# A change to a kernel

A Trainium2 kernel in Tile for eight cores. Each change is traced through the code before it is run; then its result is given, and at the end why.

## The inputs

From the reference program:

~~~python
kernel_name = 'mk_xattn_ffn_d1_seqx_r4_8d5bec'
~~~

The reference program's inputs, by name, type and shape, before any split over the cores:

~~~text
x: bfloat16 [64, 128, 256]
ctx_768: bfloat16 [64, 128, 192]
L0_xattn_Wq: bfloat16 [256, 1024]
L0_xattn_Wk: bfloat16 [192, 1024]
L0_xattn_Wv: bfloat16 [192, 1024]
L0_xattn_Wo: bfloat16 [1024, 256]
L0_xattn_bo: bfloat16 [256]
L0_xattn_q_down: bfloat16 [256, 32]
L0_xattn_q_up: bfloat16 [32, 1024]
L0_xattn_q_alpha: bfloat16 [1]
L0_xattn_k_down: bfloat16 [192, 32]
L0_xattn_k_up: bfloat16 [32, 1024]
L0_xattn_k_alpha: bfloat16 [1]
L0_xattn_v_down: bfloat16 [192, 32]
L0_xattn_v_up: bfloat16 [32, 1024]
L0_xattn_v_alpha: bfloat16 [1]
L0_xattn_o_down: bfloat16 [1024, 32]
L0_xattn_o_up: bfloat16 [32, 256]
L0_xattn_o_alpha: bfloat16 [1]
L0_xattn_Wk_ipa: bfloat16 [192, 1024]
L0_xattn_Wv_ipa: bfloat16 [192, 1024]
L0_ffn_w1: bfloat16 [1024, 256]
L0_ffn_conv_w: bfloat16 [1024, 1, 3]
L0_ffn_conv_b: bfloat16 [1024]
L0_ffn_w2: bfloat16 [256, 1024]
~~~

## The kernel

This version passes the check below.

~~~python
from contextlib import ExitStack
import concourse.bass as bass
import concourse.tile as tile
from concourse import mybir
from concourse.libnrt import PhysicalAddress
from concourse.kernels.custom_comms.operand import get_peer_info
F32 = mybir.dt.float32
BF = mybir.dt.bfloat16
FP16 = mybir.dt.float16
ALU = mybir.AluOpType
ACTF = mybir.ActivationFunctionType
AX = mybir.AxisListType
ET = mybir.EngineType
MAGIC = 12582912.0
SHIFT = 60.0
PAD = 2.0 ** -34
LIMIT = 1e33
RANKS = 8
NODE = 128
def input_shard_spec():
    s = (("core_a", "core_b", "hbm"), None, None)
    return {"x": s, "ctx_768": s}
def _routes():
    phys_of = {PhysicalAddress.from_phys(p).to_logical(): p for p in range(NODE)}
    return phys_of
class Plan:
    def __init__(self):
        self.steps = {}
    def add(self, name, fn):
        self.steps[name] = fn
    def play(self, order, warm):
        todo = dict(self.steps)
        for name in order.split():
            if name.startswith("+"):
                warm(int(name[1:]))
            else:
                todo.pop(name)()
        assert not todo, todo
ORDER = """
ctx0 ln0 fqa ctxL0 +4 fq11 fq01 fq10 k01 v110 v011 lnz0 v100 k11 v111 fq00 k02 k03 qa0 zT0 k10 v001 qb0 q12 q03 q02 k00 q00 v000 ln1 v101 q10 foa q01
k12 fo0 s1 fo6 w10 s2 x11 fo4 w11 fo2 k13 s0 v010 ws112 q13 lnz1 q11 ws101 ctx1 ws010 zT1 ws102 pv0 ikv0 ws110 ctxL1 ws111 pv1 s3 ws011 ips1 ikv1
ws100 s4 ws002 pv2 t00 ws000 vw0 x10 pv3 vw2 s5 ips0 vw4 pv4 ws012 s6 t01 ws001 vw6 pv5 s7 v211 vwd q22 ipn0 q20 k21 k20 ipt0 v200 k22 q21 ipn1 k23
v210 ipt1 v201 t10 s8 pv6 q23 wo_2 qa1 pv7 s9 ips2 wo_0 qb1 t11 wo0 ipn2 pv8 v311 s10 wo1 c10 v301 k30 q30 c11 k33 pv9 k31 w21 s11 q31 k32 ipt2 t20
s12 pv10 q33 v310 c20 c21 pv11 v300 wo_4 c30 s14 t21 q32 pv12 +1 tr0 s13 ips3 wo2 c31 s15 cv00 pv13 w20 c12 +2 pv14 cv01 tr1 c22 ipn3 pv15 cv02 mxa0
cv10 gd c32 cv03 ipt3 cv11 mx0 tr2 gs t30 tr30 cv12 mxa1 t31 bc0 wo_6 vq0 cv13 c13 cv20 mx1 wo_7 c23 tr31 cv21 c33 mm0_ bc1 cv22 vq1 tr3 mm0 cv23 c14
cv30 mxa2 c24 mx2 mm1_ tr32 cv31 c34 mm1 bc2 +1 tr4 vq2 mxa3 +6 cv40 mx3 tr33 mm2_ cv41 mxa4 mm2 bc3 mx4 vq3 +4 tr34 +1 mm3 bc4 vq4 +5 mm4
"""
SWAPPED = set("""
zT1 w10 w11 k01 q01 v000 v010 t00 t01 q11 k12 v110 t10 q20 k21 k22 v200 t20 t21 k30 k31 q31 k32 k33 v300 v310 t31
""".split())
def kernel(tc, ins, outs):
    nc = tc.nc
    x, ctx = ins["x"], ins["ctx_768"]
    A = {k[len("L0_xattn_"):]: v for k, v in ins.items() if k.startswith("L0_xattn_")}
    w1, conv_w, conv_b, w2 = (ins["L0_ffn_" + n] for n in ("w1", "conv_w", "conv_b", "w2"))
    out_v = outs[0][:, :, :].rearrange("(r b) q d -> q r b d", r=RANKS)
    with (
        tc.tile_pool(name="const", bufs=1) as cp,
        tc.tile_pool(name="small", bufs=3) as sp,
        tc.tile_pool(name="work", bufs=2) as wp,
        tc.tile_pool(name="dram", bufs=1, space=bass.MemoryType.DRAM) as dp,
        tc.tile_pool(name="psA", bufs=2, space=bass.MemoryType.PSUM) as pa,
        tc.tile_pool(name="psB", bufs=4, space=bass.MemoryType.PSUM) as pb,
    ):
        early = ExitStack()
        ep = early.enter_context(tc.tile_pool(name="early", bufs=1))
        def const(shape, dt, name):
            return cp.tile(shape, dt, name=name)
        def scratch(shape, dt, name, tag=None):
            return ep.tile(shape, dt, name=name, tag=tag or name)
        x_sb = const([128, 8, 256], BF, "x_sb")
        c_sb = scratch([128, 8, 192], BF, "c_sb")
        wq_sb = scratch([128, 2, 1024], BF, "wq_sb")
        qd = scratch([128, 2, 32], BF, "qd")
        qu = scratch([32, 1024], BF, "qu")
        alq = const([32, 1], BF, "alq")
        alkv = const([128, 1], BF, "alkv")
        kvd1 = const([128, 128], BF, "kvd1")
        kvd2 = const([64, 128], BF, "kvd2")
        wk1 = const([128, 1024], BF, "wk1")
        wk2 = const([128, 1024], BF, "wk2")
        wv1 = const([128, 1024], BF, "wv1")
        wv2 = const([128, 1024], BF, "wv2")
        wki1 = scratch([128, 1024], BF, "wki1")
        wki2 = scratch([64, 1024], BF, "wki2")
        wvi1 = scratch([128, 1024], BF, "wvi1")
        wvi2 = scratch([64, 1024], BF, "wvi2")
        wo_sb = scratch([128, 8, 256], BF, "wo_sb")
        od = scratch([128, 8, 32], BF, "od")
        ou = scratch([32, 256], BF, "ou")
        alo = const([32, 1], BF, "alo")
        bo_b = const([128, 256], BF, "bo_b")
        w1_sb = scratch([128, 8, 256], BF, "w1_sb")
        w2_sb = scratch([128, 2, 1024], BF, "w2_sb")
        cwb = scratch([128, 8, 128, 3], BF, "cwb")
        cb = const([128, 8], BF, "cb")
        ld = nc.sync.dma_start
        la = nc.scalar.dma_start
        ctx_v = ctx[:, :, :].rearrange("b q d -> q b d")
        x_v = x[:, :, :].rearrange("b q d -> q b d")
        lg = nc.gpsimd.dma_start
        ident = const([128, 128], BF, "ident")
        nc.gpsimd.memset(ident[:], 0.0)
        nc.gpsimd.affine_select(out=ident[:], in_=ident[:], compare_op=ALU.not_equal, fill=1.0,
                                base=0, pattern=[[-1, 128]], channel_multiplier=1)
        ld(out=c_sb[:, 0:4], in_=ctx_v[:, 0:4])
        la(out=x_sb[:, 0:4], in_=x_v[:, 0:4])
        for i, n in enumerate(("k", "v")):
            c0 = 64 + 32 * i
            ld(out=kvd1[:, c0:c0 + 32], in_=A[n + "_down"][0:128, :])
            la(out=kvd2[:, c0:c0 + 32], in_=A[n + "_down"][128:192, :])
        la(out=wk1[:], in_=A["Wk"][0:128, :])
        ld(out=wk2[0:64], in_=A["Wk"][128:192, :])
        ld(out=qd[:], in_=A["q_down"][:, :].rearrange("(k p) r -> p k r", p=128))
        la(out=qu[:], in_=A["q_up"][:, :])
        for i, n in enumerate(("k", "v")):
            c0 = 64 + 32 * i
            lg(out=alkv[c0:c0 + 32, :], in_=A[n + "_alpha"][:].partition_broadcast(32))
        lg(out=alq[:], in_=A["q_alpha"][:].partition_broadcast(32))
        la(out=wk2[64:96], in_=A["k_up"][:, :])
        ld(out=wq_sb[:], in_=A["Wq"][:, :].rearrange("(k p) n -> p k n", p=128))
        ld(out=wv1[:], in_=A["Wv"][0:128, :])
        ld(out=wv2[0:64], in_=A["Wv"][128:192, :])
        lg(out=wv2[96:128], in_=A["v_up"][:, :])
        ld(out=c_sb[:, 4:8], in_=ctx_v[:, 4:8])
        ld(out=x_sb[:, 4:8], in_=x_v[:, 4:8])
        ld(out=w1_sb[:], in_=w1[:, :].rearrange("(j p) d -> p j d", p=128))
        ld(out=wki1[:], in_=A["Wk_ipa"][0:128, :])
        ld(out=wki2[:], in_=A["Wk_ipa"][128:192, :])
        ld(out=wvi1[:], in_=A["Wv_ipa"][0:128, :])
        ld(out=wvi2[:], in_=A["Wv_ipa"][128:192, :])
        ld(out=wo_sb[:], in_=A["Wo"][:, :].rearrange("(t p) n -> p t n", p=128))
        ld(out=od[:], in_=A["o_down"][:, :].rearrange("(t p) r -> p t r", p=128))
        ld(out=ou[:], in_=A["o_up"][:, :])
        ld(out=alo[:], in_=A["o_alpha"][:].partition_broadcast(32))
        ld(out=bo_b[:], in_=A["bo"][:].partition_broadcast(128))
        ld(out=cwb[:].rearrange("p j c k -> p (j c k)"), in_=conv_w[:, :, :].rearrange("h o k -> (h o k)").partition_broadcast(128))
        ld(out=cb[:], in_=conv_b[:].rearrange("(j p) -> p j", p=128))
        ld(out=w2_sb[:], in_=w2[:, :].rearrange("(k p) n -> p k n", p=128))
        ones = const([128, 128], BF, "ones")
        onesf = const([128, 128], F32, "onesf")
        nhalf = const([128, 8], F32, "nhalf")
        nshift = const([128, 1], F32, "nshift")
        warm = const([128, 512], BF, "warm")
        nc.vector.memset(warm[:].bitcast(mybir.dt.uint32), 0)
        def keep_warm(n):
            p = pb.tile([128, 512], F32, name="pwarm", tag="B") if n else None
            for _ in range(n):
                nc.tensor.matmul(p[:], lhsT=warm[:, 0:128], rhs=warm[:], start=True, stop=True)
        nc.vector.memset(kvd1[:, 0:64], 0.0)
        nc.vector.memset(kvd2[:, 0:64], 0.0)
        nc.vector.memset(nhalf[:], -0.5)
        nc.vector.memset(nshift[:], -SHIFT)
        def evac(name, first):
            on_act = (first == "A") != (name in SWAPPED)
            return nc.scalar.copy if on_act else nc.vector.tensor_copy
        zT = const([128, 2, 1024], BF, "zT")
        cT1 = const([128, 8, 128], BF, "cT1")
        cT2 = const([128, 8, 128], BF, "cT2")
        cI1 = const([128, 8, 4], BF, "cI1")
        cI2 = const([64, 8, 4], BF, "cI2")
        V = const([128, 2, 2, 16, 65], BF, "V")
        Kbd = const([128, 8, 8, 8], BF, "Kbd")
        Vb = const([128, 8, 8, 8], BF, "Vb")
        VW = const([128, 4, 256], BF, "VW")
        PiT = const([128, 8, 128], BF, "PiT")
        x1 = const([128, 8, 256], F32, "x1")
        xqT = const([128, 2, 8, 130], BF, "xqT")
        res = const([128, 8, 256], BF, "res")
        ril = const([128, 8, 2, 2, 4], F32, "ril")
        vw_d = dp.tile([8, 8, 8, 256], BF, name="vw_d")
        nc.vector.memset(cT1[:, :, 124:128], 0.0)
        nc.vector.memset(cT2[0:64, :, 124:128], 0.0)
        nc.vector.memset(wk2[96:128], 0.0)
        nc.vector.memset(wv2[64:96], 0.0)
        vone = V[:, :, :, :, 64:65].rearrange("p s b h o -> p (s b) (h o)")
        nc.gpsimd.memset(vone, 1.0)
        nc.gpsimd.affine_select(out=vone, in_=vone, compare_op=ALU.is_ge, fill=PAD, base=123,
                                pattern=[[0, 4], [0, 16]], channel_multiplier=-1)
        nc.gpsimd.memset(Kbd[:].bitcast(mybir.dt.uint32), 0)
        nc.gpsimd.memset(Vb[:].bitcast(mybir.dt.uint32), 0)
        nc.gpsimd.memset(PiT[:].bitcast(mybir.dt.uint32), 0)
        nc.gpsimd.memset(xqT[:, :, :, 0:1], 0.0)
        nc.gpsimd.memset(xqT[:, :, :, 129:130], 0.0)
        nc.gpsimd.memset(ones[:], 1.0)
        nc.gpsimd.memset(onesf[:], 1.0)
        st1 = const([128, 8, 6], F32, "st1")
        mv1 = const([128, 8, 2], F32, "mv1")
        ve1 = const([128, 8], F32, "ve1")
        rs1 = const([128, 8], F32, "rs1")
        def ln1(g):
            bs = range(4 * g, 4 * g + 4)
            sl = slice(4 * g, 4 * g + 4)
            for b in bs:
                nc.vector.bn_stats(out=st1[:, b], in_=x_sb[:, b])
                nc.vector.bn_aggr(out=mv1[:, b], in_=st1[:, b])
            nc.vector.tensor_scalar_add(ve1[:, sl], mv1[:, sl, 1], 1e-5)
            nc.gpsimd.tensor_tensor(out=rs1[:, sl], in0=ve1[:, sl], in1=nhalf[:, sl], op=ALU.pow)
        zs = {}
        def ln1z(g):
            bs = range(4 * g, 4 * g + 4)
            z = wp.tile([128, 4, 256], BF, name="z")
            for i, b in enumerate(bs):
                nc.vector.tensor_scalar(out=z[:, i], in0=x_sb[:, b], scalar1=mv1[:, b, 0:1],
                                        scalar2=rs1[:, b:b + 1], op0=ALU.subtract, op1=ALU.mult)
            zs[g] = z
        def ln1t(g):
            z = zs[g]
            pt = pb.tile([128, 2, 4, 128], BF, name="pt", tag="B")
            for i in range(4):
                for k in range(2):
                    nc.tensor.transpose(pt[:, k, i, :], z[:, i, k * 128:(k + 1) * 128], ident[:])
            evac(f"zT{g}", "D")(zT[:, :, g * 512:(g + 1) * 512], pt[:].rearrange("p k b q -> p k (b q)"))
        def ctxT(g):
            sl = slice(4 * g, 4 * g + 4)
            pc = pb.tile([128, 2, 4, 128], BF, name="pc", tag="B")
            for i in range(4):
                b = 4 * g + i
                nc.tensor.transpose(pc[:, 0, i, :], c_sb[:, b, 0:128], ident[:])
                nc.tensor.transpose(pc[0:64, 1, i, :], c_sb[:, b, 128:192], ident[:])
            nc.vector.tensor_copy(cT1[:, sl, 0:124], pc[:, 0, :, 0:124])
            nc.scalar.copy(cT2[0:64, sl, 0:124], pc[0:64, 1, :, 0:124])
            nc.scalar.copy(cI1[:, sl, :], pc[:, 0, :, 124:128])
            nc.scalar.copy(cI2[:, sl, :], pc[0:64, 1, :, 124:128])
        def ctxL(g):
            sl = slice(4 * g, 4 * g + 4)
            pl = pb.tile([128, 512], F32, name="pl", tag="B")
            nc.tensor.matmul(pl[:], lhsT=kvd1[:], rhs=cT1[:, sl, :], start=True, stop=False)
            nc.tensor.matmul(pl[:], lhsT=kvd2[:], rhs=cT2[0:64, sl, :], start=False, stop=True)
            nc.vector.tensor_scalar(out=cT2[64:128, sl, :], in0=pl[64:128].rearrange("p (b q) -> p b q", b=4),
                                    scalar1=alkv[64:128, :], scalar2=1.0 / 32, op0=ALU.mult, op1=ALU.mult)
        wqe = const([128, 2, 1024], BF, "wqe")
        qdT = scratch([32, 256], BF, "qdT")
        def foldq_a():
            p = pb.tile([32, 256], BF, name="p_qd", tag="B")
            for k in range(2):
                nc.tensor.transpose(p[:, k * 128:(k + 1) * 128], qd[:, k, :], ident[:])
            nc.vector.tensor_scalar(out=qdT[:], in0=p[:], scalar1=alq[:], scalar2=1.0 / 32, op0=ALU.mult, op1=ALU.mult)
        def foldq_b(hf, k):
            pq = pb.tile([128, 512], F32, name="pq", tag="B")
            cs = slice(hf * 512, hf * 512 + 512)
            nc.tensor.matmul(pq[:], lhsT=qdT[:, k * 128:(k + 1) * 128], rhs=qu[:, cs], start=True, stop=True)
            nc.vector.tensor_tensor(out=wqe[:, k, cs], in0=pq[:], in1=wq_sb[:, k, cs], op=ALU.add)
        woe = const([128, 8, 256], BF, "woe")
        odT = scratch([32, 1024], BF, "odT")
        def foldo_a():
            p = pb.tile([32, 1024], BF, name="p_od", tag="B")
            for t in range(8):
                nc.tensor.transpose(p[:, t * 128:(t + 1) * 128], od[:, t, :], ident[:])
            nc.vector.tensor_scalar(out=odT[:], in0=p[:], scalar1=alo[:], scalar2=1.0 / 32, op0=ALU.mult, op1=ALU.mult)
        def foldo_b(t):
            pq = pb.tile([128, 2, 256], F32, name="po", tag="B")
            for i in range(2):
                nc.tensor.matmul(pq[:, i], lhsT=odT[:, (t + i) * 128:(t + i + 1) * 128], rhs=ou[:], start=True, stop=True)
            nc.vector.tensor_tensor(out=woe[:, t:t + 2], in0=pq[:], in1=wo_sb[:, t:t + 2], op=ALU.add)
        qks = {}
        def proj(g):
            ts = slice(g * 256, (g + 1) * 256)
            sl = slice(2 * g, 2 * g + 2)
            if g not in qks:
                qks[g] = (wp.tile([128, 8, 256], BF, name="qT"), wp.tile([128, 8, 256], BF, name="kT"))
            qT, kT = qks[g]
            def pk(tt):
                p = pb.tile([128, 2, 256], F32, name="pjk", tag="B")
                for i in range(2):
                    cs = slice((2 * tt + i) * 128, (2 * tt + i + 1) * 128)
                    nc.tensor.matmul(p[:, i], lhsT=wk1[:, cs], rhs=cT1[:, sl, :], start=True, stop=False)
                    nc.tensor.matmul(p[:, i], lhsT=wk2[:, cs], rhs=cT2[:, sl, :], start=False, stop=True)
                evac(f"k{g}{tt}", "D")(kT[:, 2 * tt:2 * tt + 2], p[:])
            def pq(tt):
                p = pb.tile([128, 2, 256], F32, name="pjq", tag="B")
                for i in range(2):
                    cs = slice((2 * tt + i) * 128, (2 * tt + i + 1) * 128)
                    for k in range(2):
                        nc.tensor.matmul(p[:, i], lhsT=wqe[:, k, cs], rhs=zT[:, k, ts], start=k == 0, stop=k == 1)
                evac(f"q{g}{tt}", "A")(qT[:, 2 * tt:2 * tt + 2], p[:])
            def pv(i, hf):
                b = 2 * g + i
                cs = slice(hf * 512, hf * 512 + 512)
                p = pb.tile([128, 512], F32, name="pjv", tag="B")
                nc.tensor.matmul(p[:], lhsT=cT1[:, b, :], rhs=wv1[:, cs], start=True, stop=False)
                nc.tensor.matmul(p[:], lhsT=cT2[:, b, :], rhs=wv2[:, cs], start=False, stop=True)
                dst = V[:, g % 2, i, hf * 8:hf * 8 + 8, 0:64]
                evac(f"v{g}{i}{hf}", "A" if hf else "D")(dst, p[:].rearrange("p (h d) -> p h d", d=64))
            return pk, pq, pv
        def ipa_kv(which):
            w_1, w_2, dst = ((wki1, wki2, Kbd), (wvi1, wvi2, Vb))[which]
            p = pb.tile([128, 8, 8, 4], F32, name="pki", tag="B")
            for t in range(8):
                cs = slice(t * 128, (t + 1) * 128)
                nc.tensor.matmul(p[:, t], lhsT=w_1[:, cs], rhs=cI1[:], start=True, stop=False)
                nc.tensor.matmul(p[:, t], lhsT=w_2[:, cs], rhs=cI2[:], start=False, stop=True)
            nc.vector.tensor_copy(dst[0:64, :, :, 0:4], p[0:64])
            nc.vector.tensor_copy(dst[64:128, :, :, 4:8], p[64:128])
        vwt = {}
        def ipa_vw(t):
            if t == 0:
                vwt[0] = scratch([64, 8, 256], BF, "vws", "tmp4")
            vws = vwt[0]
            p = pb.tile([64, 2, 256], F32, name="pvw", tag="B")
            for i in range(2):
                nc.tensor.matmul(p[:, i], lhsT=Vb[:, t + i].rearrange("p b c -> p (b c)"), rhs=woe[:, t + i, :], start=True, stop=True)
            evac(f"vw{t}", "A")(vws[:, t:t + 2], p[:])
        def vw_dma():
            vws = vwt[0]
            for b in range(8):
                ld(out=vw_d[b].rearrange("t c n -> c t n"), in_=vws[b * 8:(b + 1) * 8])
            vsrc = vw_d[:].rearrange("(g r) t c n -> r (t c) g n", r=2)
            for r in range(2):
                ld(out=VW[64 * r:64 * r + 64], in_=vsrc[r])
        pis = {}
        def ipa_s(g):
            qT = qks[g][0]
            p = pb.tile([128, 2, 8, 8], F32, name="psi", tag="B")
            for i in range(2):
                for t in range(8):
                    nc.tensor.matmul(p[:, i, t], lhsT=qT[:, t, i * 128:(i + 1) * 128], rhs=Kbd[:, t, 2 * g + i, :], start=True, stop=True)
            s4 = p[:].rearrange("p b t (h j) -> p (b t h) j", j=4)
            mx = sp.tile([128, 32], F32, name="imx")
            nc.vector.tensor_reduce(out=mx[:], in_=s4, axis=AX.X, op=ALU.max)
            sd = wp.tile([128, 32, 4], F32, name="isd")
            nc.vector.tensor_tensor(out=sd[:], in0=s4, in1=mx[:].unsqueeze(2).to_broadcast([128, 32, 4]), op=ALU.subtract)
            pe = wp.tile([128, 32, 4], F32, name="ipe")
            pis[g] = pe
            nc.scalar.activation(pe[:], sd[:], ACTF.Exp, scale=0.125)
        def ipa_n(g):
            pe = pis[g]
            sm = sp.tile([128, 32], F32, name="ism")
            nc.vector.tensor_reduce(out=sm[:], in_=pe[:], axis=AX.X, op=ALU.add)
            nc.vector.reciprocal(sm[:], sm[:])
            pi = wp.tile([128, 128], BF, name="ipi")
            nc.gpsimd.tensor_tensor(out=pi[:].rearrange("p (h j) -> p h j", j=4), in0=pe[:],
                                    in1=sm[:].unsqueeze(2).to_broadcast([128, 32, 4]), op=ALU.mult)
            pis[g] = pi
        def ipa_t(g):
            pi = pis[g]
            pt = pb.tile([128, 128], BF, name="pit", tag="B")
            nc.tensor.transpose(pt[:], pi[:], ident[:])
            for r in range(2):
                nc.vector.tensor_copy(PiT[64 * r:64 * r + 64, 2 * g + r, :], pt[64 * r:64 * r + 64])
        ots = {}
        def attn(g, safe=False):
            ons, ps = {}, {}
            def s_step(i, hf):
                qT, kT = qks[g]
                bs = slice(i * 128, (i + 1) * 128)
                st = pa.tile([128, 2, 4, 128], F32, name="st", tag="A")
                for ii in range(4):
                    t = hf * 4 + ii
                    for r in range(2):
                        rs = slice(64 * r, 64 * r + 64)
                        a, c = (qT, kT) if safe else (kT, qT)
                        nc.tensor.matmul(st[:, r, ii], lhsT=a[rs, t, bs], rhs=c[rs, t, bs], start=True, stop=True)
                P = wp.tile([128, 2, 4, 128], BF, name="P", bufs=3)
                ps[i, hf] = P
                if safe:
                    s8 = st[:].rearrange("p r i k -> p (r i) k")[:, :, 0:124]
                    m8 = sp.tile([128, 8], F32, name="m8")
                    nc.vector.tensor_reduce(out=m8[:], in_=s8, axis=AX.X, op=ALU.max)
                    sd = fp.tile([128, 8, 124], F32, name="sd8")
                    nc.vector.tensor_tensor(out=sd[:], in0=s8, in1=m8[:].unsqueeze(2).to_broadcast([128, 8, 124]), op=ALU.subtract)
                    Pn = fp.tile([128, 8, 128], BF, name="Pn")
                    nc.vector.memset(Pn[:, :, 124:128], 0.0)
                    nc.scalar.activation(Pn[:, :, 0:124], sd[:], ACTF.Exp, scale=0.125)
                    pt = pb.tile([128, 8, 128], BF, name="ptp", tag="B")
                    for h in range(8):
                        nc.tensor.transpose(pt[:, h], Pn[:, h], ident[:])
                    nc.vector.tensor_copy(P[:].rearrange("p r i q -> p (r i) q"), pt[:])
                else:
                    nc.scalar.activation(P[:], st[:], ACTF.Exp, bias=nshift[:], scale=0.125)
            def pv_step(i, hf):
                b = 2 * g + i
                P = ps[i, hf]
                if hf == 0:
                    ons[i] = wp.tile([128, 8, 2, 64], BF, name="On")
                On = ons[i]
                for q2 in range(2):
                    o = pb.tile([128, 2, 2, 65], F32, name="o", tag="B")
                    for r in range(2):
                        for ii in range(2):
                            t = hf * 4 + q2 * 2 + ii
                            nc.tensor.matmul(o[:, r, ii], lhsT=P[:, r, q2 * 2 + ii, :], rhs=V[:, g % 2, i, 2 * t + r, :], start=True, stop=True)
                    ri = ril[:, b, hf, :, 2 * q2:2 * q2 + 2]
                    nc.vector.reciprocal(ri, o[:, :, :, 64])
                    t0 = hf * 4 + q2 * 2
                    nc.vector.tensor_tensor(out=On[:, t0:t0 + 2].rearrange("p i r d -> p r i d"), in0=o[:, :, :, 0:64],
                                            in1=ri.unsqueeze(3).to_broadcast([128, 2, 2, 64]), op=ALU.mult)
            def t_step(i):
                On = ons[i]
                ot = pb.tile([128, 8, 128], BF, name="ot", tag="B")
                for t in range(8):
                    nc.tensor.transpose(ot[:, t], On[:, t].rearrange("p r d -> p (r d)"), ident[:])
                if i == 0:
                    ots[g] = wp.tile([128, 2, 8, 128], BF, name="OT")
                evac(f"t{g}{i}", "A")(ots[g][:, i], ot[:])
            return s_step, pv_step, t_step
        ws1 = const([128, 1], F32, "ws1")
        ws2 = const([128, 1], F32, "ws2")
        W1 = const([128, 2, 8, 3, 128], BF, "W1")
        W2 = const([128, 8, 256], BF, "W2")
        qwp = {}
        def quant_a(src, key):
            part = const([128, 1], F32, "wpart%d" % key)
            qwp[key] = part
            flat = src[:].rearrange("p a b -> p (a b)")
            lt = scratch([128, 2048], BF, "wlt", "tmp4")
            nc.scalar.activation(lt[:], flat, ACTF.Abs, accum_out=part[:])
        def quant_b(src, dst, ws, key):
            part = qwp[key]
            flat = src[:].rearrange("p a b -> p (a b)")
            lt = scratch([128, 2048], BF, "wlt", "tmp4")
            p = pb.tile([128, 1], F32, name="pw", tag="B")
            nc.tensor.matmul(p[:], lhsT=onesf[:], rhs=part[:], start=True, stop=True)
            nc.vector.tensor_scalar(out=ws[:], in0=p[:], scalar1=1.0 / 262144, scalar2=1e-5, op0=ALU.mult, op1=ALU.max)
            th = sp.tile([128, 2], F32, name="wth")
            nc.vector.tensor_scalar(out=th[:, 0:1], in0=ws[:], scalar1=0.5, scalar2=None, op0=ALU.mult)
            nc.vector.tensor_scalar(out=th[:, 1:2], in0=ws[:], scalar1=-0.5, scalar2=None, op0=ALU.mult)
            nc.vector.tensor_scalar(out=lt[:], in0=flat, scalar1=th[:, 1:2], scalar2=None, op0=ALU.is_lt)
            gt = dst[:].rearrange("p a b -> p (a b)")
            nc.vector.tensor_scalar(out=gt, in0=flat, scalar1=th[:, 0:1], scalar2=None, op0=ALU.is_gt)
            nc.gpsimd.tensor_tensor(out=gt, in0=gt, in1=lt[:], op=ALU.subtract)
        w1q = scratch([128, 8, 256], BF, "w1q")
        w2q = scratch([128, 2, 1024], BF, "w2q")
        w1t = {}
        def w1_step(jj):
            if jj == 0:
                w1t[0] = scratch([128, 2, 8, 128], BF, "w1T", "w1_sb")
            w1T = w1t[0]
            p = pb.tile([128, 2, 4, 128], BF, name="pw1", tag="B")
            for k in range(2):
                for i in range(4):
                    nc.tensor.transpose(p[:, k, i], w1q[:, 4 * jj + i, k * 128:(k + 1) * 128], ident[:])
            evac(f"w1{jj}", "A")(w1T[:, :, 4 * jj:4 * jj + 4], p[:])
        def w1_scale(k, jj, tap):
            js = slice(4 * jj, 4 * jj + 4)
            nc.gpsimd.tensor_tensor(out=W1[:, k, js, tap, :], in0=w1t[0][:, k, js], in1=cwb[:, js, :, tap], op=ALU.mult)
        def w2_step(jj):
            p = pb.tile([128, 4, 2, 128], BF, name="pw2", tag="B")
            for i in range(4):
                j = jj * 4 + i
                for k in range(2):
                    nc.tensor.transpose(p[:, i, k], w2q[:, k, j * 128:(j + 1) * 128], ident[:])
            evac(f"w2{jj}", "A")(W2[:, jj * 4:jj * 4 + 4], p[:].rearrange("p i k m -> p i (k m)"))
        st2 = const([128, 8, 6], F32, "st2")
        mv2 = const([128, 8, 2], F32, "mv2")
        sc2 = const([128, 8, 8], F32, "sc2")
        def f1(lo, n):
            bs = range(lo, lo + n)
            sl = slice(lo, lo + n)
            ve, rs, nb, am, s1, dq = (sc2[:, i, sl] for i in range(6))
            hold = {}
            def wo(i):
                b = lo + i
                if i == 0:
                    hold["y"] = pb.tile([128, n, 256], F32, name="py", tag="B")
                y = hold["y"]
                for t in range(8):
                    nc.tensor.matmul(y[:, i], lhsT=ots[b // 2][:, b % 2, t, :], rhs=woe[:, t, :], start=t == 0, stop=False)
                nc.tensor.matmul(y[:, i], lhsT=PiT[:, b, :], rhs=VW[:, b // 2, :], start=False, stop=True)
            def c1():
                y = hold["y"]
                nc.vector.tensor_tensor(out=x1[:, sl], in0=y[:], in1=x1[:, sl], op=ALU.add)
                for b in bs:
                    nc.vector.bn_stats(out=st2[:, b], in_=x1[:, b])
                    nc.vector.bn_aggr(out=mv2[:, b], in_=st2[:, b])
                nc.vector.tensor_scalar_add(ve, mv2[:, sl, 1], 1e-5)
                nc.gpsimd.tensor_tensor(out=rs, in0=ve, in1=nhalf[:, sl], op=ALU.pow)
            def c2():
                nc.vector.scalar_tensor_tensor(out=nb, in0=mv2[:, sl, 0], scalar=-1.0, in1=rs, op0=ALU.mult, op1=ALU.mult)
                z2 = wp.tile([128, n, 256], F32, name="z2")
                for i, b in enumerate(bs):
                    nc.scalar.activation(z2[:, i], x1[:, b], ACTF.Identity, bias=nb[:, i:i + 1], scale=rs[:, i:i + 1])
                hold["z2"] = z2
            def c3():
                z2 = hold["z2"]
                nc.vector.tensor_reduce(out=am, in_=z2[:], axis=AX.X, op=ALU.max, apply_absolute_value=True)
                nc.vector.tensor_scalar(out=am, in0=am, scalar1=1e-5, scalar2=None, op0=ALU.max)
                nc.vector.reciprocal(s1, am)
                nc.vector.tensor_scalar(out=s1, in0=s1, scalar1=127.0, scalar2=None, op0=ALU.mult)
                nc.vector.tensor_scalar(out=dq, in0=am, scalar1=ws1[:], scalar2=1.0 / 127, op0=ALU.mult, op1=ALU.mult)
                xq = wp.tile([128, n, 256], BF, name="xq")
                for i in range(n):
                    nc.vector.tensor_scalar(out=z2[:, i], in0=z2[:, i], scalar1=s1[:, i:i + 1], scalar2=MAGIC, op0=ALU.mult, op1=ALU.add)
                    nc.vector.tensor_scalar(out=xq[:, i], in0=z2[:, i], scalar1=MAGIC, scalar2=dq[:, i:i + 1], op0=ALU.subtract, op1=ALU.mult)
                hold["xq"] = xq
            def tr():
                xq = hold["xq"]
                pt = pb.tile([128, 2, n, 128], BF, name="ptx", tag="B")
                for i in range(n):
                    for k in range(2):
                        nc.tensor.transpose(pt[:, k, i, :], xq[:, i, k * 128:(k + 1) * 128], ident[:])
                evac(f"tr{g}{n}{lo}", "A")(xqT[:, :, sl, 1:129], pt[:])
            return wo, c1, c2, c3, tr
        yvs = {}
        def f2(lo, n):
            sl = slice(lo, lo + n)
            jn = 4 // n
            def conv(jj):
                if jj == 0:
                    yvs[lo] = wp.tile([128, 8, n * 128], BF, name="yv")
                yv = yvs[lo]
                h = pb.tile([128, jn, n * 128], F32, name="ph", tag="B")
                for i in range(jn):
                    m = 0
                    for k in range(2):
                        for tap in range(3):
                            nc.tensor.matmul(h[:, i], lhsT=W1[:, k, jj * jn + i, tap, :], rhs=xqT[:, k, sl, tap:tap + 128], start=m == 0, stop=m == 5)
                            m += 1
                for i in range(jn):
                    j = jj * jn + i
                    nc.scalar.activation(yv[:, j], h[:, i], ACTF.Silu, bias=cb[:, j:j + 1])
            return conv
        def f3(lo, n):
            w = n * 128
            sl = slice(lo, lo + n)
            s2, d2 = sc2[:, 6, sl], sc2[:, 7, sl]
            hold = {}
            def mx(part):
                yv = yvs[lo]
                if part == 0:
                    hold["m4"] = wp.tile([128, 4, w], BF, name="m4")
                m4 = hold["m4"]
                ay = wp.tile([128, 4, w], BF, name="ay")
                ys = yv[:, 4 * part:4 * part + 4]
                nc.vector.tensor_scalar(out=ay[:].bitcast(mybir.dt.uint16), in0=ys.bitcast(mybir.dt.uint16), scalar1=0x7FFF,
                                        scalar2=None, op0=ALU.bitwise_and)
                nc.vector.tensor_tensor(out=m4[:, 2 * part:2 * part + 2], in0=ay[:, 0:2], in1=ay[:, 2:4], op=ALU.max)
                if part:
                    nc.vector.tensor_tensor(out=m4[:, 0:2], in0=m4[:, 0:2], in1=m4[:, 2:4], op=ALU.max)
                    nc.vector.tensor_tensor(out=m4[:, 0], in0=m4[:, 0], in1=m4[:, 1], op=ALU.max)
            def tr():
                m4 = hold["m4"]
                pm = pb.tile([128, n, 128], BF, name="pm", tag="B")
                for i in range(n):
                    nc.tensor.transpose(pm[:, i], m4[:, 0, i * 128:(i + 1) * 128], ident[:])
                nc.vector.tensor_reduce(out=s2, in_=pm[:], axis=AX.X, op=ALU.max, apply_absolute_value=True)
                nc.vector.tensor_scalar(out=s2, in0=s2, scalar1=1e-5, scalar2=1.0 / 127, op0=ALU.max, op1=ALU.mult)
                s2b = sp.tile([128, n], BF, name="s2b")
                with nc.allow_low_precision("the same rounded scale is used to quantize and to dequantize"):
                    nc.vector.reciprocal(s2b[:], s2)
                dg = wp.tile([128, n, 128], BF, name="dg")
                nc.vector.tensor_tensor(out=dg[:], in0=ident[:].unsqueeze(1).to_broadcast([128, n, 128]),
                                        in1=s2b[:].unsqueeze(2).to_broadcast([128, n, 128]), op=ALU.mult)
                nc.vector.reciprocal(d2, s2b[:])
                nc.vector.tensor_scalar(out=d2, in0=d2, scalar1=ws2[:], scalar2=None, op0=ALU.mult)
                hold["dg"] = dg
            def bc():
                dg = hold["dg"]
                psb = pb.tile([128, w], F32, name="psb", tag="B")
                nc.tensor.matmul(psb[:], lhsT=ones[:], rhs=dg[:], start=True, stop=True)
                sb = wp.tile([128, w], BF, name="sb")
                nc.scalar.copy(sb[:], psb[:])
                hold["sb"] = sb
            def vq():
                yv, sb = yvs[lo], hold["sb"]
                v = wp.tile([128, 8, w], FP16, name="v", bufs=1)
                nc.vector.tensor_tensor(out=v[:], in0=yv[:], in1=sb[:].unsqueeze(1).to_broadcast([128, 8, w]), op=ALU.mult)
                nq = wp.tile([128, 8, w], BF, name="nq")
                nc.vector.tensor_scalar(out=nq[:], in0=v[:], scalar1=MAGIC, scalar2=MAGIC, op0=ALU.add, op1=ALU.subtract)
                hold["nq"] = nq
            def mm(i):
                nq = hold["nq"]
                b = lo + i
                p = pb.tile([128, 256], F32, name="pf", tag="B")
                for j in range(8):
                    nc.tensor.matmul(p[:], lhsT=nq[:, j, i * 128:(i + 1) * 128], rhs=W2[:, j, :], start=j == 0, stop=j == 7)
                nc.vector.scalar_tensor_tensor(out=res[:, b], in0=p[:], scalar=d2[:, i:i + 1], in1=x1[:, b], op0=ALU.mult, op1=ALU.add)
            return mx, tr, bc, vq, mm
        def x1_init(h):
            for b in (2 * h, 2 * h + 1):
                nc.gpsimd.tensor_tensor(out=x1[:, 2 * b:2 * b + 2], in0=x_sb[:, 2 * b:2 * b + 2],
                                        in1=bo_b[:].unsqueeze(1).to_broadcast([128, 2, 256]), op=ALU.add)
        mine = cp.tile([128, 1], F32, name="mine")
        every = cp.tile([128, 8, 1], F32, name="every")
        flag = cp.tile([128, 1], mybir.dt.int32, name="flag")
        def guard():
            rl = ril[:].rearrange("p b h r i -> p (b h r i)")
            lim = cp.tile([128, 2], F32, name="lim")
            okp = cp.tile([128, 1], F32, name="okp")
            nc.vector.tensor_reduce(out=lim[:, 0:1], in_=rl, axis=AX.X, op=ALU.max)
            nc.vector.tensor_reduce(out=lim[:, 1:2], in_=rl, axis=AX.X, op=ALU.min)
            nc.vector.tensor_scalar(out=okp[:], in0=lim[:, 0:1], scalar1=LIMIT, scalar2=None, op0=ALU.is_le)
            nc.vector.scalar_tensor_tensor(out=okp[:], in0=lim[:, 1:2], scalar=1.0 / LIMIT, in1=okp[:], op0=ALU.is_ge, op1=ALU.mult)
            return okp
        def guard_sum(okp):
            p = pb.tile([128, 1], F32, name="pok", tag="B")
            nc.tensor.matmul(p[:], lhsT=onesf[:], rhs=okp[:], start=True, stop=True)
            nc.vector.tensor_scalar(out=mine[:], in0=p[:], scalar1=127.5, scalar2=None, op0=ALU.is_lt)
        plan = Plan()
        def add(prio, name, fn, path, deps=(), slot=None, at=0.0):
            plan.add(name, fn)
        with tc.manual_schedule(engines={ET.PE, ET.Activation, ET.DVE, ET.Pool}):
            keep_warm(9)
            B1, A1 = ("B", 1), ("A", 1)
            for h in range(2):
                p0 = 0 if h == 0 else 15
                at = 4.3 if h == 0 else 9.5
                add(p0, f"ctx{h}", lambda h=h: ctxT(h), [("P", 1.05), ("D", 0.33), ("A|", 0.6)], slot=B1, at=at)
                add(p0, f"ctxL{h}", lambda h=h: ctxL(h), [("P", 0.55), ("D", 0.66)], [f"ctx{h}"], B1)
                add(p0 + 1, f"ln{h}", lambda h=h: ln1(h), [("D", 1.8), ("G", 1.0)], at=at)
                add(p0 + 1, f"lnz{h}", lambda h=h: ln1z(h), [("D", 1.05)], [f"ln{h}"])
                add(p0 + 1, f"zT{h}", lambda h=h: ln1t(h), [("P", 0.55), ("DA", (0.6, 0.92))], [f"lnz{h}"], B1)
            add(1, "fqa", foldq_a, [("P", 0.2), ("D", 0.26)], [], B1, at=6.0)
            fq = []
            for hf in range(2):
                for k in range(2):
                    n = f"fq{hf}{k}"
                    fq.append(n)
                    add(2 + hf, n, lambda hf=hf, k=k: foldq_b(hf, k), [("P", 0.28), ("D", 0.6)], ["fqa"], B1, at=8.0)
            for which in range(2):
                add(12 + which, f"ikv{which}", lambda w=which: ipa_kv(w), [("P", 1.3), ("D", 0.65)], ["ctx0", "ctx1"], B1, at=10.0)
            add(16, "foa", foldo_a, [("P", 0.53), ("D", 0.6)], [], B1, at=16.5)
            fo = []
            for t in range(0, 8, 2):
                fo.append(f"fo{t}")
                add(17, f"fo{t}", lambda t=t: foldo_b(t), [("P", 0.28), ("D", 0.6)], ["foa"], B1)
            vw = []
            for t in range(0, 8, 2):
                vw.append(f"vw{t}")
                add(18, f"vw{t}", lambda t=t: ipa_vw(t), [("P", 0.27), ("AD", (0.5, 0.6))], [f"fo{t}", "ikv1", "qb0"] + ([f"vw{t - 2}"] if t else []), B1)
            add(18, "vwd", vw_dma, [("V", 6.5)], vw)
            add(11, "qa0", lambda: quant_a(w1_sb, 0), [("A", 1.9)], [], at=13.0)
            add(13, "qb0", lambda: quant_b(w1_sb, w1q, ws1, 0), [("P", 0.2), ("D", 1.8), ("G", 4.1)], ["qa0"], B1)
            w1s = []
            for jj in range(2):
                add(22, f"w1{jj}", lambda jj=jj: w1_step(jj), [("P", 0.55), ("AD", (0.92, 0.62))], ["qb0"], B1, at=16.0)
            for jj in range(2):
                for k in range(2):
                    for tap in range(3):
                        w1s.append(f"ws{jj}{k}{tap}")
                        add(23, w1s[-1], lambda jj=jj, k=k, tap=tap: w1_scale(k, jj, tap), [("G", 0.95)], [f"w1{jj}"], at=20.0)
            add(23, "qa1", lambda: quant_a(w2_sb, 1), [("A", 1.9)], ["vwd"], at=18.0)
            add(24, "qb1", lambda: quant_b(w2_sb, w2q, ws2, 1), [("P", 0.1), ("D", 1.5), ("G", 4.1)], ["qa1", "vwd", "w10", "w11"], B1)
            w2s = []
            for jj in range(2):
                w2s.append(f"w2{jj}")
                add(30, f"w2{jj}", lambda jj=jj: w2_step(jj), [("P", 0.6), ("AD", (0.92, 0.62))], ["qb1"], B1)
            def A_prio(g):
                return 5 + 20 * g
            def F_prio(g):
                return 5 + 20 * (g + 1.6)
            for g in range(4):
                ap = A_prio(g)
                h = g // 2
                pk, pq, pv = (None,) * 3
                free = [f"t{g - 2}1", f"ips{g - 2}"] if g > 1 else []
                def mk(kind, *a, g=g):
                    return lambda: proj(g)[kind](*a)
                qn, kn, vn = [], [], []
                for tt in range(4):
                    kn.append(f"k{g}{tt}")
                    qn.append(f"q{g}{tt}")
                    add(ap, kn[-1], mk(0, tt), [("P", 0.54), ("DA", (0.6, 0.5))], [f"ctxL{h}"] + free, B1)
                    add(ap, qn[-1], mk(1, tt), [("P", 0.54), ("AD", (0.5, 0.6))], [f"zT{h}"] + fq[:2 if tt < 2 else 4] + free, B1)
                for i in range(2):
                    for hf in range(2):
                        vn.append(f"v{g}{i}{hf}")
                        add(ap + 1, vn[-1], mk(2, i, hf), [("P", 0.54), ("AD", (0.5, 0.6)) if hf else ("DA", (0.6, 0.5))], [f"ctxL{h}"] + free, B1)
                s_step, pv_step, t_step = attn(g)
                u = 0
                for i in range(2):
                    for hf in range(2):
                        q2 = [x for tt in (2 * hf, 2 * hf + 1) for x in (kn[tt], qn[tt])]
                        gu = 4 * g + 2 * i + hf
                        fr = [f"pv{gu - 3}"] if gu >= 3 else []
                        add(ap + 2, f"s{gu}", lambda i=i, hf=hf, f=s_step: f(i, hf), [("P", 0.32), ("Ae", 1.0)], q2 + fr, A1)
                        fr = [f"t{(gu // 2 - 2) // 2}{(gu // 2 - 2) % 2}"] if hf == 0 and gu >= 4 else []
                        prev = [f"pv{gu - 1}"] if gu else []
                        add(ap + 2, f"pv{gu}", lambda i=i, hf=hf, f=pv_step: f(i, hf), [("P", 0.32), ("D", 1.1)], [f"s{gu}", f"v{g}{i}{hf}"] + fr + prev, ("B", 2))
                    fr = [f"wo{g - 2}"] if g > 1 else []
                    add(ap + 2, f"t{g}{i}", lambda i=i, f=t_step: f(i), [("P", 0.55), ("AD", (0.92, 0.62))], [f"pv{4 * g + 2 * i + 1}"] + ([f"t{g}0"] if i else []) + fr, B1)
                add(ap + 3, f"ips{g}", lambda g=g: ipa_s(g), [("P", 0.5), ("D", 0.55), ("Ae", 0.2)], qn + ["ikv0"] + ([f"ipt{g - 2}"] if g > 1 else []), B1)
                add(ap + 3, f"ipn{g}", lambda g=g: ipa_n(g), [("D", 0.6), ("G", 0.4)], [f"ips{g}"])
                add(ap + 3, f"ipt{g}", lambda g=g: ipa_t(g), [("P", 0.08), ("D", 0.3)], [f"ipn{g}"], B1)
            hold_ok = {}
            def g0():
                hold_ok[0] = guard()
            add(200, "gd", g0, [("D", 0.7)], ["pv15"])
            add(200, "gs", lambda: guard_sum(hold_ok[0]), [("P", 0.1), ("D", 0.1)], ["gd"], B1)
            units = [(0, 2), (2, 2), (4, 2), (6, 1), (7, 1)]
            ends = []
            for u, (lo, n) in enumerate(units):
                g = lo // 2
                fp_ = F_prio(u if u < 4 else 4)
                wo, c1, c2, c3, tr = f1(lo, n)
                conv = f2(lo, n)
                mx, tr3, bc, vq, mm = f3(lo, n)
                for i in range(n):
                    nm = f"wo{g}" if i == n - 1 and lo < 6 else f"wo_{lo + i}"
                    add(fp_, nm, lambda i=i, f=wo: f(i), [("P", 1.2)], [f"t{g}{(lo + i) % 2}", f"ipt{g}", "vwd"] + fo + ([f"wo_{lo}"] if i else []), B1 if i == 0 else None, at=32.0)
                last = nm
                add(fp_, f"c1{u}", c1, [("D", 0.4 + 0.8 * n), ("G", 0.4 + 0.12 * n)], [last, f"x1{lo // 4}"])
                add(fp_, f"c2{u}", c2, [("D", 0.08), ("A", 0.5 * n)], [f"c1{u}"])
                add(fp_, f"c3{u}", c3, [("D", 0.75 + 0.93 * n)], [f"c2{u}", "qb0"])
                add(fp_, f"tr{u}", tr, [("P", 0.13 * n), ("A", 0.25 * n)], [f"c3{u}"], B1)
                nj = 8 // (4 // n)
                cn = []
                for jj in range(nj):
                    cn.append(f"cv{u}{jj}")
                    fr = [f"vq{u - 2}"] if u > 1 else []
                    add(fp_ + 1, cn[-1], lambda jj=jj, f=conv: f(jj), [("P", 1.6), ("As", 0.72 if n == 2 else 1.0)],
                        [f"tr{u}"] + w1s + fr + ([cn[-2]] if jj else []), B1)
                add(fp_ + 2, f"mxa{u}", lambda f=mx: f(0), [("D", 0.1 + 0.3 * n)], cn[:nj // 2] + ([f"tr3{u - 2}"] if u > 1 else []))
                add(fp_ + 2, f"mx{u}", lambda f=mx: f(1), [("D", 0.2 + 0.5 * n)], cn + [f"mxa{u}"])
                add(fp_ + 2, f"tr3{u}", tr3, [("P", 0.08 * n), ("D", 1.0 + 0.2 * n)], [f"mx{u}"], B1)
                add(fp_ + 2, f"bc{u}", bc, [("P", 0.07 * n), ("A", 0.15 * n)], [f"tr3{u}"], B1)
                add(fp_ + 2, f"vq{u}", vq, [("D", 0.9 * n)], [f"bc{u}"] + ([f"mm{u - 2}"] if u > 1 else []))
                for i in range(n):
                    nm = f"mm{u}" if i == n - 1 else f"mm{u}_"
                    add(fp_ + 2, nm, lambda i=i, f=mm: f(i), [("P", 1.05), ("D", 0.4)], [f"vq{u}"] + w2s + ([f"mm{u}_"] if i else []), B1)
            for h in range(2):
                add(40, f"x1{h}", lambda h=h: x1_init(h), [("G", 2.3)], ["ln0", "ln1"], at=18.0)
            plan.play(ORDER, keep_warm)
        early.close()
        late = ExitStack()
        fp = late.enter_context(tc.tile_pool(name="late", bufs=1, reuse_waits="tile"))
        phys_of = _routes()
        def gather(chunks, flags):
            sems = len(chunks) + (1 if flags else 0)
            recv = [fp.tile([128, 7, hi - lo, 256], BF, name=f"recv{lo}", tag=f"recv{lo}_{hi}") for lo, hi in chunks]
            shared = [t[:] for t in recv] + ([every[:]] if flags else [])
            with tc.collective(replica_groups=[list(range(RANKS))], shared_outs=shared, sems=sems) as cc:
                if flags:
                    cc.remote_dma_broadcast_einops(every[:], mine[:], remote_sem=cc.sems[-1], repeat="R p f -> S p R f")
                    cc.wait_inc(cc.sems[-1], 16, acquire=[every[:]])
                for ci, (lo, hi) in enumerate(chunks):
                    for arm in tc.SwitchCoreId([ET.Pool, ET.SP], n=NODE):
                        rank = arm.logical % RANKS
                        base = arm.logical - rank
                        root = PhysicalAddress.from_phys(phys_of[base])
                        if rank:
                            pi = get_peer_info(arm.pa, root)
                            cc.remote_dma(recv[ci][:, rank - 1], res[:, lo:hi, :], remote_sem=cc.sems[ci],
                                          pid=pi.peer_pid, routing_id=pi.peer_routing_id, dma_engine_mask=pi.peer_dma_mask)
                        else:
                            nc.sync.dma_start(out=out_v[:, 0, lo:hi], in_=res[:, lo:hi])
                            total = 0
                            for r in range(1, RANKS):
                                src = PhysicalAddress.from_phys(phys_of[base + r])
                                total += get_peer_info(src, root).peer_dma_mask.bit_count()
                            if ci == 0:
                                cc.wait_entry_barrier(synchronizes=[t[:] for t in recv])
                            cc.wait_inc(cc.sems[ci], total, acquire=[recv[ci][:]])
                            for i in range(lo, hi):
                                nc.sync.dma_start(out=out_v[:, 1:8, i], in_=recv[ci][:, :, i - lo])
        gather([(0, 4), (4, 6), (6, 7), (7, 8)], True)
        with nc.allow_low_precision("0 or 1"):
            nc.vector.tensor_reduce(out=flag[:], in_=every[:, :, 0], axis=AX.X, op=ALU.max)
        unsafe = nc.values_load(flag[0:1, 0:1], min_val=0, max_val=1)
        with tc.If(unsafe > 0):
            for h in range(2):
                x1_init(h)
            qks.clear()
            for g in range(4):
                pk, pq, pv = proj(g)
                for tt in range(4):
                    pk(tt)
                    pq(tt)
                for i in range(2):
                    for hf in range(2):
                        pv(i, hf)
                s_step, pv_step, t_step = attn(g, safe=True)
                for i in range(2):
                    for hf in range(2):
                        s_step(i, hf)
                        pv_step(i, hf)
                    t_step(i)
                wo, c1, c2, c3, tr = f1(2 * g, 2)
                wo(0)
                wo(1)
                for f in (c1, c2, c3, tr):
                    f()
                conv = f2(2 * g, 2)
                for jj in range(4):
                    conv(jj)
                mx, tr3, bc, vq, mm = f3(2 * g, 2)
                mx(0)
                mx(1)
                for f in (tr3, bc, vq):
                    f()
                mm(0)
                mm(1)
            gather([(0, 4), (4, 6), (6, 7), (7, 8)], False)
        late.close()
~~~

## The check

Each version is built for the chip and then run in the instruction-level simulator with its race detector on. The run must end, and the outputs must be finite and agree with the reference within bounds. A version can fail by a data race, a semaphore race, a deadlock, NaN or inf, wrong values, a read of memory that it has not written, or a refusal by the build. The simulator fills memory that was never written with NaN and refuses most reads of bytes that still belong to an earlier tile. Tile gives a tile its slot at its first write; tiles of one tag take their slots in the order in which the code first writes them, while other ready work may be reordered; a deadlock over slots is found when the kernel is built.

## Change 1, to the kernel above

~~~diff
--- before.py
+++ after.py
@@ -37,16 +37,16 @@
                 todo.pop(name)()
         assert not todo, todo
 ORDER = """
-ctx0 ln0 fqa ctxL0 +4 fq11 fq01 fq10 k01 v110 v011 lnz0 v100 k11 v111 fq00 k02 k03 qa0 zT0 k10 v001 qb0 q12 q03 q02 k00 q00 v000 ln1 v101 q10 foa q01
-k12 fo0 s1 fo6 w10 s2 x11 fo4 w11 fo2 k13 s0 v010 ws112 q13 lnz1 q11 ws101 ctx1 ws010 zT1 ws102 pv0 ikv0 ws110 ctxL1 ws111 pv1 s3 ws011 ips1 ikv1
-ws100 s4 ws002 pv2 t00 ws000 vw0 x10 pv3 vw2 s5 ips0 vw4 pv4 ws012 s6 t01 ws001 vw6 pv5 s7 v211 vwd q22 ipn0 q20 k21 k20 ipt0 v200 k22 q21 ipn1 k23
-v210 ipt1 v201 t10 s8 pv6 q23 wo_2 qa1 pv7 s9 ips2 wo_0 qb1 t11 wo0 ipn2 pv8 v311 s10 wo1 c10 v301 k30 q30 c11 k33 pv9 k31 w21 s11 q31 k32 ipt2 t20
-s12 pv10 q33 v310 c20 c21 pv11 v300 wo_4 c30 s14 t21 q32 pv12 +1 tr0 s13 ips3 wo2 c31 s15 cv00 pv13 w20 c12 +2 pv14 cv01 tr1 c22 ipn3 pv15 cv02 mxa0
-cv10 gd c32 cv03 ipt3 cv11 mx0 tr2 gs t30 tr30 cv12 mxa1 t31 bc0 wo_6 vq0 cv13 c13 cv20 mx1 wo_7 c23 tr31 cv21 c33 mm0_ bc1 cv22 vq1 tr3 mm0 cv23 c14
-cv30 mxa2 c24 mx2 mm1_ tr32 cv31 c34 mm1 bc2 +1 tr4 vq2 mxa3 +6 cv40 mx3 tr33 mm2_ cv41 mxa4 mm2 bc3 mx4 vq3 +4 tr34 +1 mm3 bc4 vq4 +5 mm4
+ln0 ctx0 fqa ctxL0 lnz0 +3 fq11 fq01 fq10 k01 v110 v011 v100 k11 v111 fq00 k02 k03 zT0 qa0 v000 k10 ln1 q12 qb0 q03 q02 k00 lnz1 q00 v101 q10 v001 foa
+q01 k12 fo2 s1 fo0 fo6 x11 w10 w11 s2 fo4 k13 ws010 s0 v010 ws101 q13 q11 ws102 ctx1 ws110 zT1 pv0 ws111 ikv0 ws011 ctxL1 ws100 pv1 s3 ips1 ws002 ikv1
+ws001 pv2 x10 s4 t00 vw0 pv3 ws012 vw2 s5 ws112 ips0 ws000 vw4 pv4 s6 t01 vw6 pv5 k23 vwd q20 s7 v211 q22 ipn0 k21 v200 ipt0 k22 ipn1 q21 k20 v210
+ipt1 v201 t10 s8 pv6 q23 wo_2 qa1 ips2 pv7 s9 wo_0 ipn2 qb1 t11 wo0 pv8 k31 s10 wo1 c10 v311 v301 k30 c11 q30 k33 pv9 w21 s11 q31 k32 ipt2 t20 s12
+pv10 q33 v310 c20 c21 pv11 v300 wo_4 c30 t21 q32 pv12 s14 s13 tr0 ips3 wo2 c31 pv13 s15 cv00 w20 c12 +2 pv14 +1 cv01 tr1 c22 ipn3 pv15 cv02 mxa0 c32
+cv10 cv03 gd ipt3 cv11 mx0 tr2 gs t30 tr30 cv12 mxa1 t31 bc0 wo_6 vq0 cv13 c13 cv20 mx1 wo_7 c23 tr31 cv21 c33 mm0_ bc1 cv22 vq1 tr3 mm0 cv23 c14 cv30
+mxa2 c24 mx2 mm1_ tr32 cv31 c34 mm1 bc2 +2 tr4 vq2 mxa3 +7 cv40 mx3 mm2_ cv41 mxa4 tr33 mm2 +2 bc3 mx4 vq3 +3 tr34 +2 mm3 bc4 vq4 +3 mm4
 """
 SWAPPED = set("""
-zT1 w10 w11 k01 q01 v000 v010 t00 t01 q11 k12 v110 t10 q20 k21 k22 v200 t20 t21 k30 k31 q31 k32 k33 v300 v310 t31
+zT1 w10 w11 k00 k01 q01 k02 v000 v010 v011 t00 t01 k10 q11 k12 q13 v101 v110 t10 q20 k22 k23 v200 v210 t20 t21 k30 k31 q31 k32 k33 v300 v310 t31
 """.split())
 def kernel(tc, ins, outs):
     nc = tc.nc
@@ -702,7 +702,7 @@
                         [f"tr{u}"] + w1s + fr + ([cn[-2]] if jj else []), B1)
                 add(fp_ + 2, f"mxa{u}", lambda f=mx: f(0), [("D", 0.1 + 0.3 * n)], cn[:nj // 2] + ([f"tr3{u - 2}"] if u > 1 else []))
                 add(fp_ + 2, f"mx{u}", lambda f=mx: f(1), [("D", 0.2 + 0.5 * n)], cn + [f"mxa{u}"])
-                add(fp_ + 2, f"tr3{u}", tr3, [("P", 0.08 * n), ("D", 1.0 + 0.2 * n)], [f"mx{u}"], B1)
+                add(fp_ + 2, f"tr3{u}", tr3, [("P", 0.08 * n), ("D", 1.0 + 0.2 * n)], [f"mx{u}", "qb1"], B1)
                 add(fp_ + 2, f"bc{u}", bc, [("P", 0.07 * n), ("A", 0.15 * n)], [f"tr3{u}"], B1)
                 add(fp_ + 2, f"vq{u}", vq, [("D", 0.9 * n)], [f"bc{u}"] + ([f"mm{u - 2}"] if u > 1 else []))
                 for i in range(n):
~~~

### Trace

1. The diff, in order.
   - ORDER is rewritten. It is the issue order of steps on PE, ACT, DVE and Pool, so it touches slot handovers, among them PSUM tags A (2 slots) and B (4), work tags `z`, `qT`, `kT`, `P` (3), `On`, `OT`, `ipe`, `ipi`, `z2`, `xq`, `yv`, `m4`, `nq`, and early tags `tmp4` and `w1_sb`.
   - The warm-up counts change.
   - SWAPPED gains `k00 k02 v011 k10 q13 v101 k23 v210` and loses `k21`, so PSUM evacuations move between ACT and DVE.
   - `tr3{u}` gets `"qb1"` in its dependency list.

2. The smallest hunk first. `def add(prio, name, fn, path, deps=(), slot=None, at=0.0)` only runs `plan.add(name, fn)`. The deps argument is dropped, so this line emits nothing. It also protects nothing, so the real order must be read from ORDER.

3. Is each name played exactly once? `todo.pop(name)()` fails on a duplicate or unknown name, and `assert not todo` on a missing one.
   - Counted: k, q 16 each; v 16; s0 to s15; pv0 to pv15; t 8; twelve ws (000..002, 010..012, 100..102, 110..112).
   - Also fo0, 2, 4, 6; vw0, 2, 4, 6; c1, c2, c3 and tr, five each; cv 4+4+4+2+2; mxa, mx, tr3x, bc, vq, five each; mm 8; wo 8.
   - `x10 x11 foa fqa gd gs vwd qa0 qa1 qb0 qb1` and the ln, ctx, zT, ikv, ips, ipn, ipt names are present. Nothing is doubled.

4. Opening steps. `ln0` now precedes `ctx0`. It reads x_sb, loaded before the schedule, and nothing from ctx.
   - `lnz0` follows ln0 and `zT0` follows lnz0.
   - `fqa` precedes the four fq steps. q12 reads wqe columns 512 and up, written by fq10 and fq11 before it; q00 follows fq00 and fq01.
   - `ln1 ... lnz1 ... zT1` is in order. `z` has two slots and two tiles.
   - `ctx1` and `ctxL1` come before k23, the first g=2 projection.

5. Scores. Does any s step read an unwritten part of qT or kT?
   - s1 needs q02 q03 k02 k03, all in the first line. s2 and s0 need q00 q01 k00 k01; q01 is the last and stands just before s1.
   - s4 needs q10 q11 k10 k11; q11 precedes ctx1. s5 needs k13 and q13, both on the second line.
   - s8 needs k20 and q21, before ipt1. s9 and ips2 need q23, which precedes both.
   - s12 follows q31 and k30. s14 reads the same t range as s12. s13 follows q33, q32, k32, k33. ips3 follows q32.
   The moved s14, still before s13, is harmless for operands.

6. P slots, three. Allocation order: s1 s2 s0 s3 s4 s5 s6 s7 s8 s9 s10 s11 s12 s14 s13 s15.
   - s3 reuses after pv0 and pv1; s4 after pv2.
   - s8: s6 and s7 live, so three with itself.
   - s12: s10 and s11 live, three.
   - After pv12 none is live, then 14, 13, and pv13 frees one before s15. Under strict rotation, s14 needs pv10, s13 needs pv11, s15 needs pv12, all earlier. No cycle forms under either reading.

7. V reuse: `V[:, g % 2, i, ...]`. v211 follows pv3, v200 pv0, v201 pv1, v210 pv2. v311 stands after pv8, past pv7; v301 past pv5; v310 and v300 past pv6 and pv4. Reads: pv8 after v200, pv9 after v201, pv12 after v300, pv14 after v310. The ones column 64 is not overwritten, since dst is `0:64`.

8. qT and kT slots. k23 is the first g=2 writer. kT of g=0 is last read at s3, and qT of g=0 at ips0, on the third line before q20. For g=3, k31 comes after s7, and q30 after ips1 and s7.

9. On and OT, two slots each.
   - On is opened at even pv: pv4 needs t00, pv6 t01, pv8 t10, pv10 t11, pv12 t20, pv14 t21. Each stands earlier; the tightest is `t20 s12 pv10 ... pv12`.
   - OT: t20 needs wo_0 and wo0, both before it; t30 needs wo1.

10. IPA branch. ikv0 precedes ips1. `ipe` is taken by ips1, ips0, ips2, ips3. ips2 moved earlier, but ipn0 and ipn1 lie on the third line, so a slot is free; ips3 has ipn2 ahead. `ipi`: ipn2 follows ipt0 and ipt1. wo_2 follows ipt1 and t10; wo_4 follows ipt2 and t20; wo2 follows t21.

11. Does PSUM tag B run out? Only `py` outlives its step. wo_2 and wo_0 hold two slots until c10 and c11, leaving two. Steps between them allocate and evacuate inside themselves; `pv_step` uses two tiles in turn. In the last part wo_4 alone is held to c12, then wo_6 to c13 and wo_7 to c14. A warm-up tile takes one slot and has no reader. The remaining slots always come free from instructions earlier in every queue, so the wait graph points backwards. Tag A tiles are read by their own exp.

12. tmp4, one slot: qa0, qb0, vw0..vwd, qa1, qb1. vw0 waits on the Pool subtract of qb0; qa1 on the vwd DMAs, which wait on the vw copies. w1T takes w1_sb's slot at w10, after qa0 and qb0 have read it. w10 precedes w11 and all ws steps.

13. FFN tail.
   - c22 has z2 slots freed by c30 and c31. c32's xq has tr0 and tr1 before it.
   - cv20 follows vq0, cv30 vq1, cv40 vq2. cv00 follows all twelve ws.
   - The moved tr33: mxa4 now takes an m4 slot before it, with u3 live. tr32 freed the other earlier, so there are two in two slots. tr33 precedes bc3; mx4 follows cv41; tr34 follows mx4.
   - nq: vq3 follows mm1, vq4 follows mm2. w20 and w21 precede mm0_. gd follows pv15, gs follows gd. c10 follows x10, c12 follows x11.

14. SWAPPED. Each `evac` returns `nc.scalar.copy` or `nc.vector.tensor_copy`, from fp32 PSUM to bf16 SBUF. The Trainium skill's "PSUM — Partial Sum Buffer" page lets both engines read PSUM in any dtype. v011 and v101 become DVE copies into 64-wide strided runs, v210 an ACT copy, all legal. Tile's dependencies follow the tiles, so here an engine change moves semaphores and puts the copy in the other engine's issue order. The guarded branch uses the same names with the same shapes.

15. Weighing. No moved read precedes its writer and no handover waits on a later step. The riskiest change is tag B with two `py` tiles held across the reshuffled fourth line; `wo1 c10 ... c11` closes it, with two slots left free. Second is the moved s14, still ahead of s13, closed by pv10 to pv12 standing earlier. The forecast is that this version passes, with the arithmetic unchanged apart from which engine rounds a copy.

Verdict before the run: it passes the check (chance of passing: 94 in 100).

### Result

The version passed the check.

## Why change 1 passed

A near version read memory that it had not written, or went out of bounds:

~~~text
concourse.bass_interp.WorkerFailure: Worker process crashed during simulation: 1 (exit code 1), 2 (exit code 1), 3 (exit code 1), 4 (exit code 1), 5 (exit code 1), 6 (exit code 1), 7 (exit code 1), 8 (exit code 1)
Worker 1 raised RuntimeError: Attempt to read data for sbuf tensor ws2_227 (id: 61) accessed memory that's uninitialized
(The other workers' errors are in this exception's `raised`, and on stderr.)
~~~

From that version to this one:

~~~diff
--- before.py
+++ after.py
@@ -38,14 +38,14 @@
         assert not todo, todo
 ORDER = """
-ln0 ctx0 fqa ctxL0 +3 fq00 k03 fq11 k01 v110 v111 k02 ctx1 k00 lnz0 v101 ikv1 qa0 ctxL1 k11 foa v000 fo4 fo6 fo2 v011 v001 zT0 v100 fq01 k13 fo0 k12
-q10 q11 q00 ln1 q01 k10 qb0 s2 v010 s0 fq10 ikv0 q12 q03 lnz1 q13 q02 ips1 s1 x10 w10 pv0 zT1 ips0 ws012 pv1 ws001 w11 vw0 ws000 s3 pv2 t00 ws011 vw2
-ws102 s4 pv3 ws110 vw4 s5 ws112 ipn0 vw6 t01 ws100 s6 ipt0 vwd pv4 q20 ws111 v200 ws010 k22 s7 ipn1 q22 k23 k20 ws002 v211 x11 v210 ipt1 q23 v201 wo_0
-ws101 qa1 wo0 pv5 k21 q21 pv6 s8 ips2 t10 s9 pv7 wo_2 ipn2 t11 s10 c10 ipt2 pv8 k33 wo1 v300 c20 c11 q33 pv9 k31 s11 q30 k30 pv10 t20 q32 k32 q31 pv11
-s13 s12 ips3 t21 c21 c30 s14 pv12 wo_4 wo2 c12 tr0 s15 v311 cv00 ipn3 v301 ipt3 v310 pv13 cv01 c22 c31 pv14 t30 cv02 wo_6 mxa0 c32 pv15 tr1 cv03 cv10
-mx0 t31 gd tr2 tr30 cv11 wo_7 c13 bc0 c14 cv12 c23 vq0 gs qb1 +2 cv13 cv20 c33 +1 tr3 c24 mxa1 cv21 mx1 c34 tr31 w21 cv22 w20 bc1 tr4 mxa2 cv23 vq1
-mm0_ cv30 mx2 tr32 mm0 mm1_ bc2 cv31 mxa3 vq2 mm1 cv40 mx3 mm2_ tr33 cv41 mxa4 mm2 bc3 mx4 vq3 +4 tr34 +2 mm3 bc4 vq4 +3 mm4
+ln0 ctx0 fqa ctxL0 lnz0 +3 fq11 fq01 fq10 k01 v110 v011 v100 k11 v111 fq00 k02 k03 zT0 qa0 v000 k10 ln1 q12 qb0 q03 q02 k00 lnz1 q00 v101 q10 v001 foa
+q01 k12 fo2 s1 fo0 fo6 x11 w10 w11 s2 fo4 k13 ws010 s0 v010 ws101 q13 q11 ws102 ctx1 ws110 zT1 pv0 ws111 ikv0 ws011 ctxL1 ws100 pv1 s3 ips1 ws002 ikv1
+ws001 pv2 x10 s4 t00 vw0 pv3 ws012 vw2 s5 ws112 ips0 ws000 vw4 pv4 s6 t01 vw6 pv5 k23 vwd q20 s7 v211 q22 ipn0 k21 v200 ipt0 k22 ipn1 q21 k20 v210
+ipt1 v201 t10 s8 pv6 q23 wo_2 qa1 ips2 pv7 s9 wo_0 ipn2 qb1 t11 wo0 pv8 k31 s10 wo1 c10 v311 v301 k30 c11 q30 k33 pv9 w21 s11 q31 k32 ipt2 t20 s12
+pv10 q33 v310 c20 c21 pv11 v300 wo_4 c30 t21 q32 pv12 s14 s13 tr0 ips3 wo2 c31 pv13 s15 cv00 w20 c12 +2 pv14 +1 cv01 tr1 c22 ipn3 pv15 cv02 mxa0 c32
+cv10 cv03 gd ipt3 cv11 mx0 tr2 gs t30 tr30 cv12 mxa1 t31 bc0 wo_6 vq0 cv13 c13 cv20 mx1 wo_7 c23 tr31 cv21 c33 mm0_ bc1 cv22 vq1 tr3 mm0 cv23 c14 cv30
+mxa2 c24 mx2 mm1_ tr32 cv31 c34 mm1 bc2 +2 tr4 vq2 mxa3 +7 cv40 mx3 mm2_ cv41 mxa4 tr33 mm2 +2 bc3 mx4 vq3 +3 tr34 +2 mm3 bc4 vq4 +3 mm4
 """
 SWAPPED = set("""
-zT0 zT1 vw2 vw6 w10 w11 w20 w21 k00 v000 v010 t01 k10 k12 q12 v101 v111 t10 k20 k22 q22 k23 v211 k30 k31 q31 q32 k33 q33 v300 v301
+zT1 w10 w11 k00 k01 q01 k02 v000 v010 v011 t00 t01 k10 q11 k12 q13 v101 v110 t10 q20 k22 k23 v200 v210 t20 t21 k30 k31 q31 k32 k33 v300 v310 t31
 """.split())
 def kernel(tc, ins, outs):
@@ -703,5 +703,5 @@
                 add(fp_ + 2, f"mxa{u}", lambda f=mx: f(0), [("D", 0.1 + 0.3 * n)], cn[:nj // 2] + ([f"tr3{u - 2}"] if u > 1 else []))
                 add(fp_ + 2, f"mx{u}", lambda f=mx: f(1), [("D", 0.2 + 0.5 * n)], cn + [f"mxa{u}"])
-                add(fp_ + 2, f"tr3{u}", tr3, [("P", 0.08 * n), ("D", 1.0 + 0.2 * n)], [f"mx{u}"], B1)
+                add(fp_ + 2, f"tr3{u}", tr3, [("P", 0.08 * n), ("D", 1.0 + 0.2 * n)], [f"mx{u}", "qb1"], B1)
                 add(fp_ + 2, f"bc{u}", bc, [("P", 0.07 * n), ("A", 0.15 * n)], [f"tr3{u}"], B1)
                 add(fp_ + 2, f"vq{u}", vq, [("D", 0.9 * n)], [f"bc{u}"] + ([f"mm{u - 2}"] if u > 1 else []))
~~~

One thing that such a reordering can break is a value handed over through a `const` tile. `ws2` is written only in `quant_b`, played as `qb1`: `nc.vector.tensor_scalar(out=ws[:], in0=p[:], ...)`. It is read in the last `tensor_scalar` of each `tr3` step, `scalar1=ws2[:]`, first by `tr30`.

`play` calls the steps in ORDER, and `add` drops its `deps`. Program order is therefore all that makes the write precede the read. Tile can order a read behind a write traced earlier, not behind one traced later.

The near version plays `mx0 t31 gd tr2 tr30` and only later `gs qb1`. Its `tr30` reads a tile with no writer yet, and the message says so: `sbuf tensor ws2_227` is uninitialized. This version has `ipn2 qb1 t11` on the fourth line of ORDER, and `tr30` stands two lines later. That placement is what keeps it right.

The `"qb1"` added to `tr3`'s list names the missing edge but emits nothing here. The sister value is also in order: `c3` reads `ws1`, and `qb0` stands on the first line, before `c30`. The written-before-read rule comes from the stated check and the message; the cause comes from the code.

The trace in hindsight. The forecast was right, but its reasons miss the deciding pair. No step sets `tr30`'s read of `ws2` against `qb1`. Step 1 named the changed dependency and step 2 rightly called it inert, but neither asked what `tr3` takes from `qb1`. Step 13 checked slots and several handovers, such as `cv00` behind the ws steps and `w20`/`w21` before `mm0_`, but not `ws2`. Step 15's "No moved read precedes its writer" is true, but the trace had not checked it for `ws2` or `ws1`.

Step 5 is false in "stands just before s1": `k12` and `fo2` stand between. Step 9 is false in "the tightest is `t20 s12 pv10 ... pv12`": twelve steps lie between `t20` and `pv12`, but nine between `t00` and `pv4`. Step 14 is false in saying that each `evac` copies from fp32 PSUM: the k, q and v tiles are fp32, but those of the zT, t, w1, w2 and tr copies are declared `BF`. The names whose engine changed are all k, q or v, so its conclusion stands.

The pass settles the slot and PSUM doubts for the build and the simulator only. The chip was not run.

To carry over. When a change reorders a hand-written step list whose declared dependencies are discarded, check for each small `const` scale, such as `ws1` and `ws2`, that its one writing step stands before its first reading step, besides checking slots.
